# A change to a kernel

A Trainium2 kernel in raw Bass. Each change is traced through the code before it is run; then its result is given, and at the end why.

## The inputs

From the reference program:

~~~python
kernel_name = 'mk_xattn_ffn_d1_seqx_r8_d9a661'
~~~

The reference program's inputs, by name, type and shape:

~~~text
x: float32 [2, 512, 128]
ctx_1024: float32 [2, 32, 128]
L0_xattn_Wq: float32 [128, 128]
L0_xattn_Wk: float32 [128, 128]
L0_xattn_Wv: float32 [128, 128]
L0_xattn_Wo: float32 [128, 128]
L0_xattn_bo: float32 [128]
L0_ffn_centroids: float32 [8, 128]
L0_ffn_gamma: float32 [8, 128]
L0_ffn_beta: float32 [8, 128]
L0_ffn_W1: float32 [8, 512, 128]
L0_ffn_b1: float32 [8, 512]
L0_ffn_W2: float32 [8, 128, 512]
L0_ffn_b2: float32 [8, 128]
~~~

## The kernel

This version passes the check below. Parts that the changes do not touch are left out, as marked.

~~~python
from contextlib import ExitStack
import concourse.bass as bass
from concourse import mybir
F32 = mybir.dt.float32
BF16 = mybir.dt.bfloat16
I32 = mybir.dt.int32
ALU = mybir.AluOpType
ACT = mybir.ActivationFunctionType
X = mybir.AxisListType.X
P = 128
B, T, D = 2, 512, 128
TB = T // P
NT = B * TB
KV = 32
H, HD = 16, 8
HC = P // KV
C = H // HC
E, F = 8, 512
FC = F // P
EPS = 1e-5
SCALE = float(HD) ** -0.5
NEG = -1e37
NS = NT + E - 1
ROW = D + 4
# ... lines 25 to 40 stand in the diff
    ctx = ExitStack()
    with ctx:
        def sb(name, shape, dt=F32):
            return ctx.enter_context(nc.sbuf_tensor(name, shape, dt))
        def sem(name):
            return ctx.enter_context(nc.semaphore(name))
        xs = sb("xs", [P, NT, D])
        xts = sb("xts", [P, NT * P])
        pas = sb("pas", [P, PA_W])
        pbs = sb("pbs", [P, PB_W])
# ... lines 51 to 62 stand in the diff
        wo_ext = pbs[:, PB["wot"]:PB["wot"] + YW]
        desc = cfs[:, CF["desc"]:CF["desc"] + E]
        kblk = sb("kblk", [P, B, H, KV])
        ctx4 = sb("ctx4", [P, B, HC, KV])
        v4 = sb("v4", [P, B, C, VW])
        ms = sb("ms", [P, B, H * KV])
# ... lines 69 to 76 stand in the diff
        nm2 = sb("nm2", [P, B, TB, 2, H], BF16)
        nmt = sb("nmt", [2 * H, B, T], BF16)
        pt = sb("pt", [P, B, C, T])
        rden = sb("rden", [P, B, TB * C, HC])
        o = sb("o", [P, B, T])
        ot = sb("ot", [P, B, T])
# ... lines 83 to 96 stand in the diff
        onesf = sb("onesf", [P, E])
        end = sb("end", [P, 2, E])
        posn = sb("posn", [P, 2, NT, E])
        slot = sb("slot", [P, NT], I32)
        ge = sb("ge", [P, 5, NS + 1, E])
        es = sb("es", [P, 2, NS + 1])
        etab = sb("etab", [P, NS + 1], I32)
        gsel = sb("gsel", [P, NS + 1])
# ... lines 105 to 110 stand in the diff
        fb = sb("fb", [P, 2, D])
        alane = sb("alane", [P, LANES])
# ... lines 113 to 145 stand in the diff
            eng.wait_ge(s_t2, n + 1)
# ... lines 147 to 161 stand in the diff
                    load_tile(sp, i * 4 + j, j)
            for n in range(12, NS):
                load_tile(sp, n, n % LANES)
# ... lines 165 to 178 stand in the diff
                c0 = PA["ctx"] + b * KV
# ... lines 180 to 245 stand in the diff
                if n >= 3:
                    send(n - 3, (n - 3) % LANES)
            for j in range(LANES):
                pool.wait_ge(s_out[j], 16 * ((NS - 1 - j) // LANES + 1))
# ... lines 250 to 295 stand in the diff
        def _(dve):
            chain = [0]
            def link(ins):
                chain[0] += 1
                ins.then_inc(s_dve, 1)
                dve.wait_ge(s_dve, chain[0])
            def stats(b):
                dve.wait_ge(s_x[b], 16)
                for t in range(b * TB, (b + 1) * TB):
                    last = nc.vector.bn_stats(st[:, t, :], xs[:, t, :])
                link(last)
                for t in range(b * TB, (b + 1) * TB):
                    last = nc.vector.bn_aggr(mv[:, t, :], st[:, t, :])
                link(last)
# ... lines 310 to 330 stand in the diff
                    v4[:, b, :, 0:HC * HD], ps[:, 5, b * P:(b + 1) * P].rearrange("p (c n) -> p c n", c=C),
                    cfs[:, CF["vmask"]:CF["vmask"] + HC * HD].unsqueeze(1).to_broadcast([P, C, HC * HD]),
                    ALU.mult).then_inc(s_v4, 1)
            normalise(1)
# ... lines 335 to 342 stand in the diff
                nc.vector.tensor_tensor(nm2[:, b, :, 1, :], nm[:, b, :, :], nm2[:, b, :, 0, :],
# ... lines 344 to 350 stand in the diff
            head_max(1, 0)
            head_max(1, 1)
            shift_rows(0)
            head_max(1, 2)
            head_max(1, 3)
            split(1)
            shift_rows(1)
            for b in range(B):
                dve.wait_ge(s_pv, b + 1)
                pv = ps[:, 4:6, :].rearrange("p a (u n) -> p (a u) n", n=64)
                link(nc.vector.reciprocal(rden[:, b, :, :], pv[:, :, HC * HD:VW]))
                nc.vector.tensor_tensor(
                    o[:, b, :].rearrange("p (u h d) -> p u h d", h=HC, d=HD),
                    pv[:, :, 0:HC * HD].rearrange("p u (h d) -> p u h d", h=HC),
                    rden[:, b, :, :].unsqueeze(3).to_broadcast([P, TB * C, HC, HD]), ALU.mult).then_inc(s_o, 1)
                t = slice(b * TB, (b + 1) * TB)
                yb = 6 if b == 0 else 2
# ... lines 368 to 390 stand in the diff
            link(nc.vector.tensor_tensor_scan(end[:, 0, :], onesf[:, :], cnt[:, 1, :], 0.0, ALU.mult, ALU.add))
            link(nc.vector.tensor_tensor(end[:, 1, :], end[:, 0, :], cnt[:, 1, :], ALU.subtract))
            link(nc.vector.tensor_tensor(posn[:, 0, :, :], rank[:, 0:NT, :],
                                         end[:, 1, :].unsqueeze(1).to_broadcast([P, NT, E]), ALU.add))
# ... lines 395 to 405 stand in the diff
                                         end[:, 0, :].unsqueeze(1).to_broadcast([P, S1, E]), ALU.is_ge))
            link(nc.vector.tensor_reduce(es[:, 0, :], ge[:, 0, :, :], X, ALU.add))
            link(nc.vector.tensor_scalar(es[:, 1, :], es[:, 0, :], float(E - 1), None, ALU.min))
            nc.vector.tensor_copy(etab[:, :], es[:, 1, :]).then_inc(s_etab, 1)
            link(nc.vector.tensor_tensor(ge[:, 1, :, :], es[:, 1, :].unsqueeze(2).to_broadcast([P, S1, E]),
# ... lines 411 to 417 left out
            dve.wait_ge(s_bcast, 1)
            nc.vector.engine_nop().then_inc(s_t2, LANES)
            nc.vector.engine_nop().then_inc(s_fin, LANES)
            nc.vector.engine_nop().then_inc(s_sentout, LANES)
            nc.vector.engine_nop().then_inc(s_zts, CREDIT)
            nc.vector.engine_nop().then_inc(s_hs, CREDIT)
            def scale_shift(n, par):
                dve.wait_ge(s_zt, n + 1)
                nc.vector.tensor_scalar(zts[:, par, :], ps[:, 6 + par, 0:P], gsel[:, bass.ds(n, 1)],
# ... lines 427 to 435 stand in the diff
                dve.wait_ge(s_sentout, n + 1)
                nc.vector.tensor_tensor(fb[:, par, :], ps[:, 4 + par, 0:D],
                                        b2b[:, bass.ds(e, 1), :].rearrange("p a n -> p (a n)"),
                                        ALU.add).then_inc(s_fb, 1)
                dve.wait_ge(s_fb, n + 1)
                nc.vector.scalar_tensor_tensor(fin[:, lane, :], fb[:, par, :], alane[:, lane:lane + 1],
                                               t2[:, lane, :], ALU.mult, ALU.add).then_inc(s_fin, 1)
            scale_shift(0, 0)
            for s in range(2):
                scale_shift(s + 1, (s + 1) % 2)
                e = dve.value_load(etab[0:1, s:s + 1], min_val=0, max_val=E - 1)
                add_bias(s, s % 2, e)
            regs = [dve.alloc_register(name=f"dve_expert{k}") for k in range(6)]
            with dve.Fori(0, 3) as i:
                dve.load(regs, etab[0:1, bass.ds(i * 4, 6)])
                ee = [dve.snap(r, min_val=0, max_val=E - 1) for r in regs]
                for j in range(4):
                    s = i * 4 + 2 + j
                    scale_shift(s + 1, (j + 1) % 2)
                    add_bias(s, j % 2, ee[j + 2])
                    finish(i * 4 + j, j % 2, j, ee[j])
            ee = [dve.value_load(etab[0:1, n:n + 1], min_val=0, max_val=E - 1) for n in range(12, NS)]
            add_bias(NS - 1, (NS - 1) % 2, ee[2])
            for n in range(12, NS):
                finish(n, n % 2, n % LANES, ee[n - 12])
        @block.tensor
        def _(pe):
            mm = nc.tensor.matmul
# ... lines 464 to 509 stand in the diff
                n = b * C + c
                if n >= 2:
                    pe.wait_ge(s_exp, n - 1)
                pe.wait_ge(s_nmts, b + 1)
                bank = ps[:, 2 + c % 2, :]
                mm(bank, ms[:, b, c * P:(c + 1) * P], xnt[:, b * T:(b + 1) * T], start=True, stop=False)
                mm(bank[:, 0:KV], causal, identb[0:KV, 0:KV], start=False, stop=False)
                mm(bank, cbs[0:2 * H, CB["spread"] + c * P:CB["spread"] + (c + 1) * P], nmt[:, b, :],
                   start=False, stop=True).then_inc(s_st, 1)
            def weigh(b, c):
                pe.wait_ge(s_exp, b * C + c + 1)
                for k in range(TB):
                    u = k * C + c
                    last = mm(ps[:, 4 + u // 8, (u % 8) * 64:(u % 8) * 64 + VW], pt[:, b, c, k * P:(k + 1) * P],
# ... lines 524 to 545 stand in the diff
            scores(1, 2)
            scores(1, 3)
# ... lines 548 to 567 stand in the diff
                last = mm(rank[:, t + 1:, :], cbs[:, CB["ones"]:CB["ones"] + P],
                          oh[:, t:t + 1, :].to_broadcast([P, NT - t, E]), start=False, stop=t == NT - 1)
            last.then_inc(s_rank, 1)
            def turn(n, par, lane, seen):
# ... lines 572 to 587 stand in the diff
                for c in range(FC):
                    last = mm(ps[:, 4 + par, 0:D], hts[:, par, c * P:(c + 1) * P],
                              w2s[:, bass.ds(e, 1), c * D:(c + 1) * D].rearrange("p a n -> p (a n)"),
# ... lines 591 to 623 stand in the diff
    r = np.arange(P)
    cf[:, CF["ident"]:CF["ident"] + P] = np.eye(P)
    cf[:, CF["center"]:CF["center"] + P] = np.eye(P) - 1.0 / D
    cf[:, CF["hmask"]:CF["hmask"] + H] = r[:, None] // HD == np.arange(H)[None]
# ... lines 628 to 633 left out
    cb = np.zeros((P, CB_W), np.float32)
# ... lines 635 to 637 left out
    rows = np.arange(2 * H)[:, None] % H
# ... lines 639 to 641 left out
def kernel(x, ctx_1024, L0_xattn_Wq, L0_xattn_Wk, L0_xattn_Wv, L0_xattn_Wo, L0_xattn_bo, L0_ffn_centroids,
# ... lines 643 to 647 left out
    def a(v):
        return np.asarray(v)
    cf, cb = constants()
    arrays = {
        "x": np.ascontiguousarray(a(x)),
        "xt": np.ascontiguousarray(a(x).reshape(B * T, D).T),
        "pa": np.ascontiguousarray(np.concatenate([
# ... lines 655 to 664 stand in the diff
    nc = bacc.Bacc("TRN2", target_bir_lowering=False, num_devices=1)
    aps = [nc.dram_tensor(f"in_{k}", v.shape, mb.dt.from_np(v.dtype), kind="ExternalInput").ap()
           for k, v in arrays.items()]
    out = nc.dram_tensor("out", (B, T, D), mb.dt.float32, kind="ExternalOutput").ap()
# ... lines 669 to 671 left out
~~~

## The check

Each version is built for the chip and then run in the instruction-level simulator with its race detector on. The run must end, and the outputs must be finite and agree with the reference within bounds. A version can fail by a data race, a semaphore race, a deadlock, NaN or inf, wrong values, a read of memory that it has not written, or a refusal by the build. The simulator fills memory that was never written with NaN and refuses most reads of bytes that still belong to an earlier tile.

## Change 1, to the kernel above

~~~diff
--- before.py
+++ after.py
@@ -25,16 +25,17 @@
 LANES = 4
 VW = HC * HD + HC
 YW = D + E
+STOK = (0, 1, 5)
 NOBODY = 4096.0
 PA = dict(wk=0, ctx=128, wv=192, wq=320)
 PA_W = 448
-PB = dict(wo=0, wot=128, cen=256, gam=264, bet=272, bo=280)
-PB_W = 281
+PB = dict(wo=0, wot=128, cen=256, gam=264, bet=272, b1=280, bo=312)
+PB_W = 313
 CF = dict(ident=0, gap=128, center=136, hmask=264, vmask=280, ones=312, desc=316, token=324, expert=332, slot=340)
 CF_W = 356
 CB = dict(ident=0, before=128, ones=256, spread=384, causal=896)
 CB_W = 1024
-def xattn_moe(nc, x, xt, pa, pb, cf, cb, b12, w1, w2, out):
+def xattn_moe(nc, x, xt, pa, pb, cf, cb, b2, w1, w2, out):
     rows = nc.dram_tensor("dispatched", [NS * P, ROW], F32, kind="Internal").ap()
     out_rows = out.rearrange("b t d -> (b t) d")
     x_tiles = x.rearrange("b (t p) d -> b p t d", p=P)
@@ -51,12 +52,11 @@
         cfs = sb("cfs", [P, CF_W])
         cbw = sb("cbw", [P, CB_W], mybir.dt.uint16)
         cbs = cbw[:, :].bitcast(BF16)
-        b12s = sb("b12s", [1, E * F + E * D])
+        b2s = sb("b2s", [1, E * D])
         w1s = sb("w1s", [P, E, F])
         w2s = sb("w2s", [P, E, FC * D])
-        b12b = sb("b12b", [P, E * F + E * D])
-        b1b = b12b[:, 0:E * F].rearrange("p (e f) -> p e f", e=E)
-        b2b = b12b[:, E * F:].rearrange("p (e d) -> p e d", e=E)
+        b2b = sb("b2b", [P, E, D])
+        b1t = pbs[:, PB["b1"]:PB["b1"] + E * FC].rearrange("p (e c) -> p e c", e=E)
         ident = cfs[:, 0:P]
         identb = cbs[:, 0:P]
         identc = cfs[:, 0:YW]
@@ -69,8 +69,9 @@
         st = sb("st", [P, NT, 6])
         mv = sb("mv", [P, NT, 2])
         ve = sb("ve", [P, NT])
-        mhalf = sb("mhalf", [P, 2, NT])
+        sd = sb("sd", [P, NT])
         rs = sb("rs", [P, NT])
+        tiny = sb("tiny", [P, 4])
         xn = sb("xn", [P, NT, D])
         xnt = sb("xnt", [P, NT * P])
         nm = sb("nm", [P, B, TB, H])
@@ -83,14 +84,13 @@
         st2 = sb("st2", [P, NT, 6])
         mv2 = sb("mv2", [P, NT, 2])
         u2 = sb("u2", [P, B, 2, TB])
+        sd2 = sb("sd2", [P, B, 2, TB])
         r2 = sb("r2", [P, B, 2, TB])
-        nmr = sb("nmr", [P, B, 3, TB])
+        nmr = sb("nmr", [P, B, TB])
         mx = sb("mx", [P, NT])
         top = sb("top", [P, 3, B, TB, E])
         mx2 = sb("mx2", [P, NT])
         oh = sb("oh", [P, NT + 1, E], BF16)
-        sm = sb("sm", [P, NT])
-        al = sb("al", [P, 2, NT])
         pay = sb("pay", [P, NT, ROW])
         fill = sb("fill", [P, ROW])
         cnt = sb("cnt", [P, 2, E], I32)
@@ -105,6 +105,7 @@
         bsel = sb("bsel", [P, NS + 1])
         zl = sb("zl", [P, LANES, ROW])
         zts = sb("zts", [P, 2, P])
+        w1c = sb("w1c", [P, 2, F])
         hs = sb("hs", [P, 2, F])
         hts = sb("hts", [P, 2, F])
         t2 = sb("t2", [P, LANES, D])
@@ -113,33 +114,25 @@
         idx = sb("idx", [P, NS], I32)
         fin = sb("fin", [P, LANES, D])
         ps = ctx.enter_context(nc.psum_tensor("ps", [P, 8, 512], F32))
+        def sems(names):
+            return [sem(n) for n in names.split()]
         s_x = [sem(f"s_x{b}") for b in range(B)]
-        s_pa, s_pb, s_cf, s_cb, s_xt, s_b12, s_w1, s_w2 = [
-            sem(n) for n in ("s_pa", "s_pb", "s_cf", "s_cb", "s_xt", "s_b12", "s_w1", "s_w2")]
-        s_fill, s_prefill = sem("s_fill"), sem("s_prefill")
-        s_const, s_bcast, s_ctx4 = sem("s_const"), sem("s_bcast"), sem("s_ctx4")
-        s_kt, s_kblk, s_v4p, s_v4, s_vones = sem("s_kt"), sem("s_kblk"), sem("s_v4p"), sem("s_v4"), sem("s_vones")
-        s_cent, s_cents, s_woc, s_wocs = sem("s_cent"), sem("s_cents"), sem("s_woc"), sem("s_wocs")
-        s_m, s_ms = sem("s_m"), sem("s_ms")
-        s_ve, s_rs, s_xn, s_xnt, s_xnts = sem("s_ve"), sem("s_rs"), sem("s_xn"), sem("s_xnt"), sem("s_xnts")
-        s_xb = sem("s_xb")
-        s_stok, s_max, s_split, s_nmt, s_nmts = (
-            sem("s_stok"), sem("s_max"), sem("s_split"), sem("s_nmt"), sem("s_nmts"))
-        s_st, s_exp, s_pv, s_o, s_ot, s_ots, s_y = (
-            sem("s_st"), sem("s_exp"), sem("s_pv"), sem("s_o"), sem("s_ot"), sem("s_ots"), sem("s_y"))
-        s_mv2, s_mx, s_oh, s_sm, s_ex, s_al, s_nmr, s_paya, s_z = (
-            sem("s_mv2"), sem("s_mx"), sem("s_oh"), sem("s_sm"), sem("s_ex"), sem("s_al"), sem("s_nmr"),
-            sem("s_paya"), sem("s_z"))
-        s_rank, s_slot, s_etab, s_gsel, s_sent = (
-            sem("s_rank"), sem("s_slot"), sem("s_etab"), sem("s_gsel"), sem("s_sent"))
-        s_dve, s_pool = sem("s_dve"), sem("s_pool")
+        s_pa, s_pb, s_cf, s_cb, s_xt, s_b2, s_w1, s_w2, s_prefill = sems(
+            "s_pa s_pb s_cf s_cb s_xt s_b2 s_w1 s_w2 s_prefill")
+        s_fill, s_const, s_bcast, s_ctx4, s_kt, s_kblk, s_v4p, s_v4, s_vones = sems(
+            "s_fill s_const s_bcast s_ctx4 s_kt s_kblk s_v4p s_v4 s_vones")
+        s_cent, s_cents, s_woc, s_wocs, s_m, s_ms, s_xb = sems("s_cent s_cents s_woc s_wocs s_m s_ms s_xb")
+        s_ve, s_sd, s_xn, s_xnt, s_xnts = sems("s_ve s_sd s_xn s_xnt s_xnts")
+        s_stok, s_max, s_split, s_nmt, s_nmts = sems("s_stok s_max s_split s_nmt s_nmts")
+        s_st, s_exp, s_pv, s_o, s_ot, s_ots, s_y = sems("s_st s_exp s_pv s_o s_ot s_ots s_y")
+        s_mx, s_oh, s_u2, s_sd2, s_nmr, s_paya, s_z, s_rank, s_slot, s_etab, s_sent = sems(
+            "s_mx s_oh s_u2 s_sd2 s_nmr s_paya s_z s_rank s_slot s_etab s_sent")
         s_zl = [sem(f"s_zl{j}") for j in range(LANES)]
-        s_zt, s_zts, s_h, s_hs, s_ht, s_hts, s_f, s_fin, s_t2 = (
-            sem("s_zt"), sem("s_zts"), sem("s_h"), sem("s_hs"), sem("s_ht"), sem("s_hts"), sem("s_f"),
-            sem("s_fin"), sem("s_t2"))
-        s_fb, s_sentout = sem("s_fb"), sem("s_sentout")
-        s_yread = sem("s_yread")
+        s_zt, s_zts, s_w1c, s_h, s_hs, s_hts, s_f, s_fb, s_fin, s_t2, s_al = sems(
+            "s_zt s_zts s_w1c s_h s_hs s_hts s_f s_fb s_fin s_t2 s_al")
         s_out = [sem(f"s_out{j}") for j in range(LANES)]
+        s_sentout = sem("s_sentout")
+        s_dve, s_pool = sems("s_dve s_pool")
         CREDIT = 2
         block = ctx.enter_context(nc.Block())
         def load_tile(eng, n, lane):
@@ -147,15 +140,18 @@
             eng.dma_start(zl[:, lane, :], rows[bass.ds(n * P, P), :]).then_inc(s_zl[lane], 16)
         @block.sync
         def _(sp):
-            for b in range(B):
-                sp.dma_start(xs[:, b * TB:(b + 1) * TB, :], x_tiles[b]).then_inc(s_x[b], 16)
+            sp.dma_start(xs[:, 0:TB, :], x_tiles[0]).then_inc(s_x[0], 16)
             sp.dma_start(cfs[:, :], cf).then_inc(s_cf, 16)
+            sp.dma_start(xs[:, TB:, :], x_tiles[1]).then_inc(s_x[1], 16)
+            sp.dma_start(pbs[:, :], pb).then_inc(s_pb, 16)
+            sp.dma_start(xts[:, :], xt).then_inc(s_xt, 16)
             sp.dma_start(cbw[:, :], cb).then_inc(s_cb, 16)
-            sp.dma_start(xts[:, :], xt).then_inc(s_xt, 16)
+            sp.dma_start(b2s[:, :], b2).then_inc(s_b2, 16)
             sp.wait_ge(s_fill, 2)
             sp.dma_start(rows.rearrange("(s p) d -> p s d", p=P),
                          fill[:, :].unsqueeze(1).to_broadcast([P, NS, ROW])).then_inc(s_prefill, 16)
             sp.dma_start(w1s[:, :, :], w1).then_inc(s_w1, 16)
+            sp.dma_start(w2s[:, :, :], w2).then_inc(s_w2, 16)
             sp.wait_ge(s_sent, 16 * NT)
             with sp.Fori(0, 3) as i:
                 for j in range(4):
@@ -165,14 +161,10 @@
         @block.gpsimd
         def _(pool):
             chain = [0]
-            def link(ins):
-                chain[0] += 1
-                ins.then_inc(s_pool, 1)
-                pool.wait_ge(s_pool, chain[0])
-            nc.gpsimd.memset(mhalf[:, :, :], -0.5).then_inc(s_const, 1)
+            nc.gpsimd.memset(tiny[:, :], 1.0).then_inc(s_const, 1)
             nc.gpsimd.memset(fill[:, 0:ROW - 1], 0.0).then_inc(s_fill, 1)
             nc.gpsimd.memset(fill[:, ROW - 1:ROW], NOBODY).then_inc(s_fill, 1)
-            nc.gpsimd.memset(oh[:, NT, :], 0.0).then_inc(s_const, 1)
+            nc.gpsimd.memset(oh[:, NT, :], 0.0)
             nc.gpsimd.memset(onesf[:, :], 1.0).then_inc(s_const, 1)
             pool.wait_ge(s_pa, 16)
             for b in range(B):
@@ -180,66 +172,43 @@
                 last = nc.gpsimd.tensor_copy(ctx4[:, b, :, :],
                                              pas[:, c0:c0 + KV].unsqueeze(1).to_broadcast([P, HC, KV]))
             last.then_inc(s_ctx4, 1)
-            pool.wait_ge(s_const, 1)
-            for b in range(B):
-                t = slice(b * TB, (b + 1) * TB)
-                pool.wait_ge(s_ve, b + 1)
-                nc.gpsimd.tensor_tensor(rs[:, t], ve[:, t], mhalf[:, 0, t], ALU.pow).then_inc(s_rs, 1)
             pool.wait_ge(s_cf, 16)
             nc.gpsimd.tensor_copy(v4[:, :, :, HC * HD:].rearrange("p b c h -> p (b c) h"),
                                   cfs[:, CF["ones"]:CF["ones"] + HC].unsqueeze(1).to_broadcast([P, B * C, HC])
                                   ).then_inc(s_vones, 1)
-            pool.wait_ge(s_b12, 16)
-            nc.gpsimd.partition_broadcast(b12b[:, :], b12s[0:1, :], channels=P).then_inc(s_bcast, 1)
-            nc.gpsimd.tensor_copy(pay[:, :, D + 3:D + 4].rearrange("p t o -> p (t o)"),
-                                  cfs[:, CF["token"]:CF["token"] + NT]).then_inc(s_paya, 1)
-            for b in range(B):
-                t = slice(b * TB, (b + 1) * TB)
-                mean = mv2[:, t, 0]
-                var = mv2[:, t, 1]
-                pool.wait_ge(s_mv2, b + 1)
-                nc.gpsimd.tensor_scalar(u2[:, b, 0, :], var, 1.0, EPS, ALU.mult, ALU.add)
-                link(nc.gpsimd.tensor_scalar(u2[:, b, 1, :], var, 1.0 + EPS, EPS * EPS, ALU.mult, ALU.add))
-                link(nc.gpsimd.tensor_tensor(r2[:, b, :, :], u2[:, b, :, :], mhalf[:, :, 0:TB], ALU.pow))
-                link(nc.gpsimd.tensor_scalar(nmr[:, b, 0, :], r2[:, b, 1, :], -1.0, 1.0, ALU.mult, ALU.mult))
-                nc.gpsimd.tensor_tensor(nmr[:, b, 0, :], nmr[:, b, 0, :], mean, ALU.mult).then_inc(s_nmr, 1)
-                pool.wait_ge(s_mx, b + 1)
-                nc.gpsimd.tensor_tensor(sm[:, t], r2[:, b, 0, :], mx[:, t], ALU.mult).then_inc(s_sm, 1)
-                link(nc.gpsimd.tensor_scalar(nmr[:, b, 1, :], r2[:, b, 0, :], 1.0, 1.0, ALU.mult, ALU.add))
-                link(nc.gpsimd.tensor_tensor(nmr[:, b, 2, :], nmr[:, b, 1, :], r2[:, b, 1, :], ALU.mult))
-                nc.gpsimd.tensor_tensor(pay[:, t, D], nmr[:, b, 2, :], u2[:, b, 1, :], ALU.mult).then_inc(s_paya, 1)
-                nc.gpsimd.tensor_copy(pay[:, t, D + 1], mean).then_inc(s_paya, 1)
+            nc.gpsimd.tensor_copy(pay[:, :, D + 3], cfs[:, CF["token"]:CF["token"] + NT]).then_inc(s_paya, 1)
+            pool.wait_ge(s_b2, 16)
+            nc.gpsimd.partition_broadcast(b2b[:, :, :].rearrange("p e d -> p (e d)"), b2s[0:1, :],
+                                          channels=P).then_inc(s_bcast, 1)
             pool.wait_ge(s_prefill, 16)
             pool.wait_ge(s_slot, 1)
-            pool.wait_ge(s_paya, 1 + 2 * B)
-            pool.wait_ge(s_al, B)
-            pool.wait_ge(s_z, NT)
-            for t in range(NT):
-                nc.gpsimd.indirect_dma_start(
-                    out=rows, out_offset=bass.IndirectOffsetOnAxis(ap=slot[:, t:t + 1], axis=0),
-                    in_=pay[:, t, :], in_offset=None).then_inc(s_sent, 16)
+            for b in range(B):
+                pool.wait_ge(s_paya, 2 + b)
+                pool.wait_ge(s_z, (b + 1) * 2)
+                for t in range(b * TB, (b + 1) * TB):
+                    nc.gpsimd.indirect_dma_start(
+                        out=rows, out_offset=bass.IndirectOffsetOnAxis(ap=slot[:, t:t + 1], axis=0),
+                        in_=pay[:, t, :], in_offset=None).then_inc(s_sent, 16)
             def add_up(n, lane):
                 zrow = zl[:, lane, :]
                 pool.wait_ge(s_zl[lane], (n // LANES + 1) * 16)
                 pool.wait_ge(s_fin, n + 1)
                 pool.wait_ge(s_zt, n + 1)
+                pool.wait_ge(s_al, n + 1)
                 nc.gpsimd.tensor_copy(idx[:, n:n + 1], zrow[:, D + 3:D + 4]).then_inc(s_pool, 1)
-                nc.gpsimd.tensor_copy(alane[:, lane:lane + 1], zrow[:, D + 2:D + 3]).then_inc(s_pool, 1)
                 nc.gpsimd.tensor_scalar(t2[:, lane, :], zrow[:, 0:D], zrow[:, D:D + 1], zrow[:, D + 1:D + 2],
-                                        ALU.mult, ALU.add).then_inc(s_pool, 1)
-                chain[0] += 3
-                pool.wait_ge(s_pool, chain[0])
-                nc.gpsimd.engine_nop().then_inc(s_t2, 1)
+                                        ALU.mult, ALU.add).then_inc(s_t2, 1)
             def send(n, lane):
-                if n >= LANES - 1:
-                    m = n - (LANES - 1)
-                    pool.wait_ge(s_out[m % LANES], 16 * (m // LANES + 1))
-                    nc.gpsimd.engine_nop().then_inc(s_sentout, 1)
+                pool.wait_ge(s_pool, n + 1)
                 pool.wait_ge(s_fin, n + 1 + LANES)
                 nc.gpsimd.indirect_dma_start(
                     out=out_rows, out_offset=bass.IndirectOffsetOnAxis(ap=idx[:, n:n + 1], axis=0),
                     in_=fin[:, lane, :], in_offset=None, bounds_check=B * T - 1, oob_is_err=False
                 ).then_inc(s_out[lane], 16)
+                if 2 <= n < NS - 2:
+                    m = n - 2
+                    pool.wait_ge(s_out[m % LANES], 16 * (m // LANES + 1))
+                    nc.gpsimd.engine_nop().then_inc(s_sentout, 1)
             for n in range(NS + 3):
                 if n < NS:
                     add_up(n, n % LANES)
@@ -250,46 +219,73 @@
         @block.scalar
         def _(act):
             act.dma_start(pas[:, :], pa).then_inc(s_pa, 16)
-            act.dma_start(pbs[:, :], pb).then_inc(s_pb, 16)
-            act.dma_start(b12s[:, :], b12).then_inc(s_b12, 16)
-            act.dma_start(w2s[:, :, :], w2).then_inc(s_w2, 16)
+            act.wait_ge(s_const, 1)
+            nc.scalar.activation(tiny[:, 1:2], tiny[:, 0:1], ACT.Sqrt)
+            def std(b):
+                act.wait_ge(s_ve, b + 1)
+                t = slice(b * TB, (b + 1) * TB)
+                nc.scalar.activation(sd[:, t], ve[:, t], ACT.Sqrt).then_inc(s_sd, 1)
+            std(0)
             act.wait_ge(s_cent, 1)
-            nc.scalar.copy(cfs[:, CF["gap"]:CF["gap"] + E], ps[:, 6, 0:E]).then_inc(s_cents, 1)
-            for b in range(B):
-                act.wait_ge(s_m, b + 1)
-                nc.scalar.copy(ms[:, b, :], ps[:, b, :]).then_inc(s_ms, 1)
-                act.wait_ge(s_xnt, b + 1)
-                nc.scalar.copy(xnt[:, b * T:(b + 1) * T], ps[:, 2 + b, :]).then_inc(s_xnts, 1)
+            nc.scalar.copy(cfs[:, CF["gap"]:CF["gap"] + E], ps[:, 0, 0:E]).then_inc(s_cents, 1)
+            act.wait_ge(s_m, 1)
+            nc.scalar.copy(ms[:, 0, :], ps[:, 6, :]).then_inc(s_ms, 1)
+            act.wait_ge(s_xnt, 1)
+            nc.scalar.copy(xnt[:, 0:T], ps[:, 2, :]).then_inc(s_xnts, 1)
             act.wait_ge(s_woc, 1)
-            nc.scalar.copy(pbs[:, PB["cen"]:PB["cen"] + E], ps[:, 7, 0:E]).then_inc(s_wocs, 1)
+            nc.scalar.copy(pbs[:, PB["cen"]:PB["cen"] + E], ps[:, 1, 0:E]).then_inc(s_wocs, 1)
+            std(1)
+            act.wait_ge(s_m, 2)
+            nc.scalar.copy(ms[:, 1, :], ps[:, 7, :]).then_inc(s_ms, 1)
+            act.wait_ge(s_xnt, 2)
+            nc.scalar.copy(xnt[:, T:], ps[:, 3, :]).then_inc(s_xnts, 1)
             act.wait_ge(s_xt, 16)
             act.wait_ge(s_pb, 16)
             nc.scalar.activation(xts[:, :], xts[:, :], ACT.Identity, bias=pbs[:, PB["bo"]:PB["bo"] + 1]
                                  ).then_inc(s_xb, 1)
+            nc.scalar.activation(tiny[:, 2:3], tiny[:, 0:1], ACT.Exp)
             for b in range(B):
                 for c in range(C):
                     act.wait_ge(s_st, b * C + c + 1)
                     nc.scalar.activation(pt[:, b, c, :], ps[:, 2 + c % 2, :], ACT.Exp, scale=SCALE).then_inc(s_exp, 1)
+            nc.scalar.activation(tiny[:, 1:2], tiny[:, 0:1], ACT.Sqrt)
             for b in range(B):
                 act.wait_ge(s_ot, b + 1)
                 nc.scalar.copy(ot[:, b, :], ps[:, b, :]).then_inc(s_ots, 1)
+                act.wait_ge(s_u2, b + 1)
+                nc.scalar.activation(sd2[:, b, :, :], u2[:, b, :, :], ACT.Sqrt).then_inc(s_sd2, 1)
                 yb = 6 if b == 0 else 2
                 act.wait_ge(s_nmr, b + 1)
-                act.wait_ge(s_yread, b + 1)
-                for k in range(TB):
-                    t = b * TB + k
-                    y = ps[:, yb + k // 2, (k % 2) * 256:(k % 2) * 256 + D]
-                    nc.scalar.activation(pay[:, t, 0:D], y, ACT.Identity, scale=r2[:, b, 1, k:k + 1],
-                                         bias=nmr[:, b, 0, k:k + 1]).then_inc(s_z, 1)
-                act.wait_ge(s_sm, b + 1)
-                nc.scalar.activation(al[:, 0, b * TB:(b + 1) * TB], sm[:, b * TB:(b + 1) * TB], ACT.Exp,
-                                     scale=-1.0).then_inc(s_ex, 1)
+                for k in range(2):
+                    last = nc.scalar.activation(pay[:, b * TB + k, 0:D], ps[:, yb, k * 256:k * 256 + D], ACT.Identity,
+                                                scale=r2[:, b, 1, k:k + 1], bias=nmr[:, b, k:k + 1])
+                last.then_inc(s_z, 1)
+            nc.scalar.activation(tiny[:, 3:4], tiny[:, 0:1], ACT.Sigmoid)
+            act.wait_ge(s_etab, 1)
+            act.wait_ge(s_w1, 16)
+            def stage(n, par, lane, seen, e, later=True):
+                if later:
+                    act.wait_ge(s_h, n - 1)
+                nc.scalar.copy(w1c[:, par, :], w1s[:, bass.ds(e, 1), :].rearrange("p a n -> p (a n)")
+                               ).then_inc(s_w1c, 1)
+                act.wait_ge(s_zl[lane], seen * 16 + 16)
+                act.wait_ge(s_fin, n + 1)
+                nc.scalar.activation(alane[:, lane:lane + 1], zl[:, lane, D + 2:D + 3], ACT.Sigmoid).then_inc(s_al, 1)
             def relu(n, par):
-                act.wait_ge(s_ht, n + 1)
-                nc.scalar.activation(hts[:, par, :], ps[:, 2 + par, :], ACT.Relu).then_inc(s_hts, 1)
+                act.wait_ge(s_hs, n + 1 + CREDIT)
+                nc.scalar.activation(hts[:, par, :], hs[:, par, :], ACT.Relu).then_inc(s_hts, 1)
+            for n in range(2):
+                e = act.value_load(etab[0:1, n:n + 1], min_val=0, max_val=E - 1)
+                stage(n, n, n, 0, e, later=False)
+            regs = [act.alloc_register(name=f"act_expert{k}") for k in range(4)]
             with act.Fori(0, 3) as i:
+                act.load(regs, etab[0:1, bass.ds(i * 4 + 2, 4)])
+                ee = [act.snap(r, min_val=0, max_val=E - 1) for r in regs]
                 for j in range(4):
+                    stage(i * 4 + 2 + j, j % 2, (2 + j) % LANES, i + (2 + j) // LANES, ee[j])
                     relu(i * 4 + j, j % 2)
+            e = act.value_load(etab[0:1, NS - 1:NS], min_val=0, max_val=E - 1)
+            stage(NS - 1, 0, (NS - 1) % LANES, (NS - 1) // LANES, e)
             for n in range(12, NS):
                 relu(n, n % 2)
         @block.vector
@@ -310,21 +306,24 @@
                 t = slice(b * TB, (b + 1) * TB)
                 nc.vector.tensor_scalar(ve[:, t], mv[:, t, 1], EPS, None, ALU.add).then_inc(s_ve, 1)
             def normalise(b):
-                dve.wait_ge(s_rs, b + 1)
+                dve.wait_ge(s_sd, b + 1)
+                link(nc.vector.reciprocal(rs[:, b * TB:(b + 1) * TB], sd[:, b * TB:(b + 1) * TB]))
                 for t in range(b * TB, (b + 1) * TB):
                     last = nc.vector.tensor_scalar(xn[:, t, :], xs[:, t, :], mv[:, t, 0:1], rs[:, t:t + 1],
                                                    ALU.subtract, ALU.mult)
                 last.then_inc(s_xn, 1)
-            stats(0)
-            dve.wait_ge(s_cf, 16)
-            dve.wait_ge(s_kt, 1)
-            for b in range(B):
+            def spread_keys(b):
                 nc.vector.tensor_tensor(
                     kblk[:, b, :, :], ps[:, 4, b * KV:(b + 1) * KV].unsqueeze(1).to_broadcast([P, H, KV]),
                     cfs[:, CF["hmask"]:CF["hmask"] + H].unsqueeze(2).to_broadcast([P, H, KV]),
                     ALU.mult).then_inc(s_kblk, 1)
+            stats(0)
+            dve.wait_ge(s_cf, 16)
+            dve.wait_ge(s_kt, 1)
+            spread_keys(0)
+            normalise(0)
+            spread_keys(1)
             stats(1)
-            normalise(0)
             dve.wait_ge(s_v4p, 1)
             for b in range(B):
                 nc.vector.tensor_tensor(
@@ -335,8 +334,8 @@
             def head_max(b, k):
                 n = b * TB + k
                 dve.wait_ge(s_stok, n + 1)
-                return nc.vector.tensor_reduce(nm[:, b, k, :], ps[:, n % 2, :].rearrange("p (h k) -> p h k", h=H),
-                                               X, ALU.max, negate=True).then_inc(s_max, 1)
+                nc.vector.tensor_reduce(nm[:, b, k, :], ps[:, STOK[n % 3], :].rearrange("p (h k) -> p h k", h=H),
+                                        X, ALU.max, negate=True).then_inc(s_max, 1)
             def split(b):
                 dve.wait_ge(s_max, (b + 1) * TB)
                 link(nc.vector.tensor_copy(nm2[:, b, :, 0, :], nm[:, b, :, :]))
@@ -344,7 +343,8 @@
                                         ALU.subtract).then_inc(s_split, 1)
             def shift_rows(b):
                 dve.wait_ge(s_nmt, b + 1)
-                nc.vector.tensor_copy(nmt[:, b, :], ps[0:2 * H, 4 + b, 0:T // 2].bitcast(BF16)).then_inc(s_nmts, 1)
+                nc.vector.tensor_copy(nmt[:, b, :], ps[0:2 * H, 4, b * (T // 2):(b + 1) * (T // 2)].bitcast(BF16)
+                                      ).then_inc(s_nmts, 1)
             for k in range(TB):
                 head_max(0, k)
             split(0)
@@ -368,23 +368,40 @@
                 ys = ps[:, yb:yb + 2, :].rearrange("p a (t n) -> p (a t) n", t=2)
                 dve.wait_ge(s_y, b + 1)
                 for k in range(TB):
-                    nc.vector.bn_stats(st2[:, b * TB + k, :], ys[:, k, 0:D])
+                    last = nc.vector.bn_stats(st2[:, b * TB + k, :], ys[:, k, 0:D])
                 sc = ys[:, :, D:YW]
                 nc.vector.tensor_reduce(mx[:, t], sc, X, ALU.max).then_inc(s_mx, 1)
                 dve.wait_ge(s_mx, b + 1)
-                nc.vector.tensor_tensor(top[:, 0, b, :, :], sc, mx[:, t].unsqueeze(2).to_broadcast([P, TB, E]),
-                                        ALU.is_equal).then_inc(s_yread, 1)
-                dve.wait_ge(s_yread, b + 1)
-                for k in range(TB):
-                    last = nc.vector.bn_aggr(mv2[:, b * TB + k, :], st2[:, b * TB + k, :])
-                last.then_inc(s_mv2, 1)
+                for k in range(TB):
+                    nc.vector.bn_aggr(mv2[:, b * TB + k, :], st2[:, b * TB + k, :])
+                link(nc.vector.tensor_tensor(top[:, 0, b, :, :], sc, mx[:, t].unsqueeze(2).to_broadcast([P, TB, E]),
+                                             ALU.is_equal))
+                nc.vector.tensor_scalar(u2[:, b, 0, :], mv2[:, t, 1], EPS, None, ALU.add)
+                nc.vector.tensor_scalar(u2[:, b, 1, :], mv2[:, t, 1], 1.0 + EPS, EPS * EPS, ALU.mult,
+                                        ALU.add).then_inc(s_u2, 1)
                 descb = desc.unsqueeze(1).to_broadcast([P, TB, E])
                 link(nc.vector.tensor_tensor(top[:, 1, b, :, :], top[:, 0, b, :, :], descb, ALU.mult))
                 link(nc.vector.tensor_reduce(mx2[:, t], top[:, 1, b, :, :], X, ALU.max))
                 nc.vector.tensor_tensor(oh[:, t, :], descb, mx2[:, t].unsqueeze(2).to_broadcast([P, TB, E]),
                                         ALU.is_equal).then_inc(s_oh, 1)
+                dve.wait_ge(s_sd2, b + 1)
+                link(nc.vector.reciprocal(r2[:, b, :, :], sd2[:, b, :, :]))
+                nc.vector.scalar_tensor_tensor(nmr[:, b, :], mv2[:, t, 0], -1.0, r2[:, b, 1, :], ALU.mult,
+                                               ALU.mult).then_inc(s_nmr, 1)
+                def payload():
+                    for k in range(2, TB):
+                        last = nc.vector.tensor_scalar(pay[:, b * TB + k, 0:D], ys[:, k, 0:D],
+                                                       mv2[:, b * TB + k, 0:1], r2[:, b, 1, k:k + 1],
+                                                       ALU.subtract, ALU.mult)
+                    last.then_inc(s_z, 1)
+                    nc.vector.scalar_tensor_tensor(pay[:, t, D], r2[:, b, 0, :], 1.0, sd2[:, b, 1, :], ALU.add,
+                                                   ALU.mult)
+                    nc.vector.tensor_copy(pay[:, t, D + 1], mv2[:, t, 0])
+                    nc.vector.tensor_tensor(pay[:, t, D + 2], r2[:, b, 0, :], mx[:, t], ALU.mult).then_inc(s_paya, 1)
+                if b == 0:
+                    payload()
             dve.wait_ge(s_rank, 1)
-            dve.wait_ge(s_const, 3)
+            dve.wait_ge(s_const, 2)
             rank = ps[:, 5, 0:(NT + 1) * E].rearrange("p (t e) -> p t e", e=E)
             link(nc.vector.tensor_scalar(cnt[:, 0, :], rank[:, NT, :], float(P - 1), None, ALU.add))
             link(nc.vector.tensor_scalar(cnt[:, 1, :], cnt[:, 0, :], -P, None, ALU.bitwise_and))
@@ -395,11 +412,7 @@
             link(nc.vector.tensor_tensor(posn[:, 1, :, :], posn[:, 0, :, :], oh[:, 0:NT, :], ALU.mult))
             with nc.allow_low_precision("whole numbers below 2^11"):
                 nc.vector.tensor_reduce(slot[:, :], posn[:, 1, :, :], X, ALU.add).then_inc(s_slot, 1)
-            for b in range(B):
-                t = slice(b * TB, (b + 1) * TB)
-                dve.wait_ge(s_ex, b + 1)
-                link(nc.vector.tensor_scalar(al[:, 1, t], al[:, 0, t], 1.0, None, ALU.add))
-                nc.vector.reciprocal(pay[:, t, D + 2], al[:, 1, t]).then_inc(s_al, 1)
+            payload()
             S1 = NS + 1
             link(nc.vector.tensor_tensor(ge[:, 0, :, :],
                                          cfs[:, CF["slot"]:CF["slot"] + S1].unsqueeze(2).to_broadcast([P, S1, E]),
@@ -427,9 +440,10 @@
                                         bsel[:, bass.ds(n, 1)], ALU.mult, ALU.add).then_inc(s_zts, 1)
             def add_bias(n, par, e):
                 dve.wait_ge(s_h, n + 1)
-                nc.vector.tensor_tensor(hs[:, par, :], ps[:, par, :],
-                                        b1b[:, bass.ds(e, 1), :].rearrange("p a n -> p (a n)"),
-                                        ALU.add).then_inc(s_hs, 1)
+                nc.vector.tensor_tensor(hs[:, par, :].rearrange("p (c n) -> p c n", c=FC),
+                                        ps[:, par, :].rearrange("p (c n) -> p c n", c=FC),
+                                        b1t[:, bass.ds(e, 1), :].rearrange("p a c -> p (a c)").unsqueeze(2)
+                                        .to_broadcast([P, FC, P]), ALU.add).then_inc(s_hs, 1)
             def finish(n, par, lane, e):
                 dve.wait_ge(s_f, n + 1)
                 dve.wait_ge(s_t2, n + 1 + LANES)
@@ -464,46 +478,53 @@
             pe.wait_ge(s_pa, 16)
             mm(ps[:, 4, 0:B * KV], pas[:, 0:P], pas[:, PA["ctx"]:PA["ctx"] + B * KV],
                start=True, stop=True).then_inc(s_kt, 1)
+            pe.wait_ge(s_cf, 16)
+            pe.wait_ge(s_pb, 16)
+            mm(ps[:, 0, 0:E], cfs[:, CF["center"]:CF["center"] + P], pbs[:, PB["cen"]:PB["cen"] + E],
+               start=True, stop=True).then_inc(s_cent, 1)
+            def fold_keys(b):
+                pe.wait_ge(s_kblk, b + 1)
+                mm(ps[:, 6 + b, :], pas[:, PA["wq"]:PA["wq"] + P], kblk[:, b, :, :].rearrange("p h k -> p (h k)"),
+                   start=True, stop=True).then_inc(s_m, 1)
+            def turn_x(b):
+                pe.wait_ge(s_xn, b + 1)
+                for k in range(TB):
+                    last = nc.tensor.transpose(ps[:, 2 + b, k * P:(k + 1) * P], xn[:, b * TB + k, :], ident)
+                last.then_inc(s_xnt, 1)
+            fold_keys(0)
+            turn_x(0)
+            pe.wait_ge(s_cents, 1)
+            mm(ps[:, 1, 0:E], pbs[:, PB["wo"]:PB["wo"] + P], cfs[:, CF["gap"]:CF["gap"] + E],
+               start=True, stop=True).then_inc(s_woc, 1)
+            fold_keys(1)
             pe.wait_ge(s_ctx4, 1)
             for b in range(B):
-                last = mm(ps[:, 5, b * P:(b + 1) * P],
-                          ctx4[:, b, :, :].rearrange("p r k -> p (r k)"),
+                last = mm(ps[:, 5, b * P:(b + 1) * P], ctx4[:, b, :, :].rearrange("p r k -> p (r k)"),
                           pas[:, PA["wv"]:PA["wv"] + P], start=True, stop=True)
             last.then_inc(s_v4p, 1)
-            pe.wait_ge(s_cf, 16)
-            pe.wait_ge(s_pb, 16)
-            mm(ps[:, 6, 0:E], cfs[:, CF["center"]:CF["center"] + P], pbs[:, PB["cen"]:PB["cen"] + E],
-               start=True, stop=True).then_inc(s_cent, 1)
-            for b in range(B):
-                pe.wait_ge(s_kblk, b + 1)
-                mm(ps[:, b, :], pas[:, PA["wq"]:PA["wq"] + P], kblk[:, b, :, :].rearrange("p h k -> p (h k)"),
-                   start=True, stop=True).then_inc(s_m, 1)
-                pe.wait_ge(s_xn, b + 1)
-                for k in range(TB):
-                    last = nc.tensor.transpose(ps[:, 2 + b, k * P:(k + 1) * P], xn[:, b * TB + k, :], ident)
-                last.then_inc(s_xnt, 1)
-            pe.wait_ge(s_cents, 1)
-            mm(ps[:, 7, 0:E], pbs[:, PB["wo"]:PB["wo"] + P], cfs[:, CF["gap"]:CF["gap"] + E],
-               start=True, stop=True).then_inc(s_woc, 1)
             pe.wait_ge(s_cb, 16)
             causal = cbs[0:KV, CB["causal"]:CB["causal"] + P]
             def scores(b, k):
                 n = b * TB + k
+                bank = ps[:, STOK[n % 3], :]
                 pe.wait_ge(s_ms, b + 1)
                 pe.wait_ge(s_xnts, b + 1)
-                if n < 2:
-                    pe.wait_ge(s_ms, n + 1)
-                else:
-                    pe.wait_ge(s_max, n - 1)
-                last = mm(ps[:, n % 2, :], xnt[:, n * P:(n + 1) * P], ms[:, b, :], start=True, stop=k > 0)
+                if n == 1:
+                    pe.wait_ge(s_wocs, 1)
+                if n == 2:
+                    pe.wait_ge(s_v4, B)
+                if n >= 3:
+                    pe.wait_ge(s_max, n - 2)
+                last = mm(bank, xnt[:, n * P:(n + 1) * P], ms[:, b, :], start=True, stop=k > 0)
                 if k == 0:
-                    last = mm(ps[:, n % 2, :].rearrange("p (c n) -> p c n", c=C), identb[0:KV, :],
+                    last = mm(bank.rearrange("p (c n) -> p c n", c=C), identb[0:KV, :],
                               causal.unsqueeze(1).to_broadcast([KV, C, P]), start=False, stop=True)
                 last.then_inc(s_stok, 1)
             def shift_cols(b):
                 pe.wait_ge(s_split, b + 1)
                 for k in range(TB):
-                    last = nc.tensor.transpose(ps[0:2 * H, 4 + b, k * 64:(k + 1) * 64].bitcast(BF16),
+                    c0 = b * (T // 2) + k * 64
+                    last = nc.tensor.transpose(ps[0:2 * H, 4, c0:c0 + 64].bitcast(BF16),
                                                nm2[:, b, k, :, :].rearrange("p a h -> p (a h)"), identb)
                 last.then_inc(s_nmt, 1)
             def scores_t(b, c):
@@ -524,22 +545,27 @@
                               v4[:, b, c, :], start=True, stop=True)
                 if c == C - 1:
                     last.then_inc(s_pv, 1)
-            def project(b):
+            def y_of(b, k):
+                return ps[:, (6 if b == 0 else 2) + k // 2, (k % 2) * 256:(k % 2) * 256 + YW]
+            def residual(b):
+                for k in range(TB):
+                    mm(y_of(b, k), xts[:, (b * TB + k) * P:(b * TB + k + 1) * P], identc, start=k % 2 == 0,
+                       stop=False, skip_group_check=True)
+            def turn_o(b):
                 pe.wait_ge(s_o, b + 1)
                 for k in range(TB):
                     last = nc.tensor.transpose(ps[:, b, k * P:(k + 1) * P], o[:, b, k * P:(k + 1) * P], ident)
                 last.then_inc(s_ot, 1)
-                yb = 6 if b == 0 else 2
-                pe.wait_ge(s_xb, 1)
-                pe.wait_ge(s_wocs, 1)
+            def project(b):
                 pe.wait_ge(s_ots, b + 1)
                 for k in range(TB):
-                    y = ps[:, yb + k // 2, (k % 2) * 256:(k % 2) * 256 + YW]
-                    mm(y, xts[:, (b * TB + k) * P:(b * TB + k + 1) * P], identc, start=True, stop=False)
-                    last = mm(y, ot[:, b, k * P:(k + 1) * P], wo_ext, start=False, stop=True)
+                    last = mm(y_of(b, k), ot[:, b, k * P:(k + 1) * P], wo_ext, start=False, stop=True,
+                              skip_group_check=True)
                 last.then_inc(s_y, 1)
-            for k in range(TB):
+            for k in range(3):
                 scores(0, k)
+            turn_x(1)
+            scores(0, 3)
             scores(1, 0)
             scores(1, 1)
             shift_cols(0)
@@ -548,20 +574,25 @@
             for c in range(C):
                 scores_t(0, c)
             shift_cols(1)
-            pe.wait_ge(s_v4, B)
+            pe.wait_ge(s_xb, 1)
+            pe.wait_ge(s_ms, B)
+            residual(0)
             pe.wait_ge(s_vones, 1)
             pe.wait_ge(s_nmts, B)
             for c in range(C):
                 scores_t(1, c)
                 weigh(0, c)
+            turn_o(0)
+            weigh(1, 0)
+            weigh(1, 1)
             project(0)
-            pe.wait_ge(s_o, 1)
-            for c in range(C):
-                weigh(1, c)
+            weigh(1, 2)
+            weigh(1, 3)
+            residual(1)
+            turn_o(1)
             project(1)
             pe.wait_ge(s_oh, B)
-            pe.wait_ge(s_const, 3)
-            pe.wait_ge(s_o, B)
+            pe.wait_ge(s_const, 2)
             rank = ps[:, 5, 0:(NT + 1) * E].rearrange("p (t e) -> p t e", e=E)
             mm(rank, cbs[:, CB["before"]:CB["before"] + P], oh[:, :, :], start=True, stop=False)
             for t in range(NT):
@@ -572,16 +603,14 @@
                 pe.wait_ge(s_zl[lane], seen * 16 + 16)
                 pe.wait_ge(s_zts, n + 1)
                 nc.tensor.transpose(ps[:, 6 + par, 0:P], zl[:, lane, 0:D], ident).then_inc(s_zt, 1)
-            def first(n, par, e):
+            def first(n, par):
+                pe.wait_ge(s_w1c, n + 1)
                 pe.wait_ge(s_zts, n + 1 + CREDIT)
                 pe.wait_ge(s_hs, n + 1)
-                mm(ps[:, par, :], zts[:, par, :], w1s[:, bass.ds(e, 1), :].rearrange("p a n -> p (a n)"),
-                   start=True, stop=True).then_inc(s_h, 1)
-            def turn_h(n, par):
-                pe.wait_ge(s_hs, n + 1 + CREDIT)
                 for c in range(FC):
-                    last = nc.tensor.transpose(ps[:, 2 + par, c * P:(c + 1) * P], hs[:, par, c * P:(c + 1) * P], ident)
-                last.then_inc(s_ht, 1)
+                    last = mm(ps[:, par, c * P:(c + 1) * P], w1c[:, par, c * P:(c + 1) * P], zts[:, par, :],
+                              start=True, stop=True)
+                last.then_inc(s_h, 1)
             def second(n, par, e):
                 pe.wait_ge(s_hts, n + 1)
                 pe.wait_ge(s_fin, n + 1 + LANES - 2)
@@ -591,33 +620,25 @@
                               start=c == 0, stop=c == FC - 1)
                 last.then_inc(s_f, 1)
             pe.wait_ge(s_etab, 1)
-            pe.wait_ge(s_w1, 16)
             pe.wait_ge(s_w2, 16)
             turn(0, 0, 0, 0)
             turn(1, 1, 1, 0)
-            e = pe.value_load(etab[0:1, 0:1], min_val=0, max_val=E - 1)
-            first(0, 0, e)
+            first(0, 0)
             turn(2, 0, 2, 0)
-            e = pe.value_load(etab[0:1, 1:2], min_val=0, max_val=E - 1)
-            first(1, 1, e)
-            turn_h(0, 0)
-            regs = [pe.alloc_register(name=f"pe_expert{k}") for k in range(6)]
+            first(1, 1)
+            regs = [pe.alloc_register(name=f"pe_expert{k}") for k in range(4)]
             with pe.Fori(0, 3) as i:
-                pe.load(regs, etab[0:1, bass.ds(i * 4, 6)])
+                pe.load(regs, etab[0:1, bass.ds(i * 4, 4)])
                 ee = [pe.snap(r, min_val=0, max_val=E - 1) for r in regs]
                 for j in range(4):
                     s = i * 4 + 2 + j
                     turn(s + 1, (j + 1) % 2, (3 + j) % LANES, i + (3 + j) // LANES)
-                    first(s, j % 2, ee[j + 2])
-                    turn_h(s - 1, (j + 1) % 2)
+                    first(s, j % 2)
                     second(s - 2, j % 2, ee[j])
             ee = [pe.value_load(etab[0:1, n:n + 1], min_val=0, max_val=E - 1) for n in range(12, NS)]
-            first(14, 0, ee[2])
-            turn_h(13, 1)
-            second(12, 0, ee[0])
-            turn_h(14, 0)
-            second(13, 1, ee[1])
-            second(14, 0, ee[2])
+            first(NS - 1, 0)
+            for n in range(12, NS):
+                second(n, n % 2, ee[n - 12])
 def constants():
     import numpy as np
     cf = np.zeros((P, CF_W), np.float32)
@@ -655,10 +676,10 @@
             a(L0_xattn_Wk).T, a(ctx_1024).reshape(B * KV, D).T, a(L0_xattn_Wv).T, a(L0_xattn_Wq)], axis=1)),
         "pb": np.ascontiguousarray(np.concatenate([
             a(L0_xattn_Wo), a(L0_xattn_Wo).T, a(L0_ffn_centroids).T, a(L0_ffn_gamma).T, a(L0_ffn_beta).T,
-            a(L0_xattn_bo)[:, None]], axis=1)),
+            a(L0_ffn_b1).reshape(E * FC, P).T, a(L0_xattn_bo)[:, None]], axis=1)),
         "cf": cf,
         "cb": cb,
-        "b12": np.ascontiguousarray(np.concatenate([a(L0_ffn_b1).reshape(1, -1), a(L0_ffn_b2).reshape(1, -1)], axis=1)),
+        "b2": np.ascontiguousarray(a(L0_ffn_b2).reshape(1, -1)),
         "w1": np.ascontiguousarray(a(L0_ffn_W1).transpose(2, 0, 1)),
         "w2": np.ascontiguousarray(a(L0_ffn_W2).reshape(E, D, FC, P).transpose(3, 0, 2, 1).reshape(P, E, FC * D)),
     }
~~~

### Trace

**Step 1. Hunks in order.**
- Constants: STOK = (0, 1, 5), `b1` in `pb`, PB_W 313.
- Buffers: b12s/b12b/mhalf/sm/al go; b2s, b2b, sd, sd2, tiny and w1c come in. Semaphores are regrouped.
- SP: DMA order changes, w2 moves to SP.
- Pool: all pow work goes. s_const counts 2, the scatter is split by batch, add_up and send change their waits.
- ACT: Sqrt for deviations, new banks 0, 1, 6, 7, `stage` (w1c, alane), and `relu` reads hs in SBUF.
- DVE: reciprocals, `spread_keys`, three score banks, `payload`, add_bias with b1t.
- PE: reordered prologue, both shift_cols in bank 4, `residual`, `first` through w1c, turn_h gone.
- Host: b1 goes into `pb`, b2 alone.

**Step 2. Early banks.** Cent uses bank 0, woc bank 1, fold_keys 6 and 7, turn_x 2 and 3, kt 4, v4p 5. Scores n=0 on bank 0 follows `pe.wait_ge(s_cents, 1)`; n=1 waits s_wocs 1; n=2 on bank 5 waits s_v4 2; n=3..7 wait s_max n-2, so the read of n-3 is finished. No overlap.

**Step 3. Does shift_cols(1) hit bank 4 while shift_rows(0) reads it?** It waits s_split 2. DVE issues shift_rows(0) before head_max(1,2), head_max(1,3) and split(1), whose linked copy holds it back. The s_split wait closes this. weigh(0,c) on banks 4 and 5 follows s_nmts 2, after every head_max.

**Step 4. Written bits in `residual`.** Bank 6: k=0 has start=True and clears the bank's bits; k=1 has start=False at column 256 and overwrites because its bits are clear. project then accumulates with start=False. The Trainium skill's PSUM page gives this idiom for disjoint columns. residual(0) waits s_ms 2 for banks 6 and 7. residual(1) on banks 2 and 3 comes after weigh(1,3), which waited s_exp 8. weigh(1,0) comes after turn_o(0) waited s_o 1.

**Step 5. ACT and DVE on y.** ACT reads k=0,1 in bank yb after s_nmr; DVE's payload reads k=2,3 in bank yb+1. DVE's whole-bank reads precede s_nmr. These are different banks. The later payload() call sees b=1 by closure, as intended.

**Step 6. Can s_z reach 2 with the wrong increments?** ACT's b=1 increment needs s_nmr 2, after DVE's payload(0). DVE's b=1 payload needs s_sd2 2, after ACT's b=0 increment. The pairs are ordered. s_paya has one Pool increment (token copy) and two from DVE; Pool waits 2 first. DVE's second increment has no printed wait on the token copy, so 2 could on paper be met by the two DVE increments. The token copy does sit earlier on the waiting Pool queue and its work is far earlier in time. This stays a secondary suspicion.

**Step 7. Return credits.** `send` increments s_sentout for n=2..12, which is 11, plus 4 credits = 15. finish(14) asks for 15. finish(n) needs the output of n-4, counted at send(n-2). No deadlock.

**Step 8. alane and zl.** ACT writes alane for n after s_fin n+1, which is finish(n-4). DVE reads it after s_t2, and Pool waited s_al n+1 before that increment. The reload of zl also rests on s_t2, after s_zt and s_al. Both close.

**Step 9. w1c.** stage(n) waits s_h n-1, so first(n-2) has finished with that half. first(n) waits s_w1c n+1. Closed.

**Step 10. hs: who protects the half read by relu(n-2) from add_bias(n)?** The removed turn_h ran on PE, and turn_h(n-2) was issued before first(n), so s_h n+1 covered the reuse. Now the reader is ACT: `nc.scalar.activation(hts[:, par, :], hs[:, par, :], ACT.Relu)`. The writer, add_bias, has only `dve.wait_ge(s_h, n + 1)`.

First reuse, n=2, hs[:, 0, :]. ACT order: stage(0), stage(1), stage(2), relu(0). stage(2) first copies w1c and increments s_w1c to 3, then waits for s_zl[2] and s_fin 3, runs the Sigmoid, and only then comes relu(0).

PE: first(2) needs s_w1c 3, s_zts 5 and s_hs 3. The last is 2 credits plus add_bias(0), the writer of the data, not its reader. In the loop PE issues turn(3), first(2), then second(0); s_hts 1 is awaited only in second(0), after first(2). So s_h reaches 3 without relu(0).

DVE: scale_shift(3) waits s_zt 4, from turn(3), which needs s_zts and zl[3] only. Then add_bias(2) waits s_h 3 and writes hs[:, 0, :]. finish(0), which would imply second(0) and relu(0), is issued after add_bias(2). Nothing orders relu(0)'s read before this write.

**Step 11. Middle trip, n=6.** Before add_bias(6) DVE has done finish(3), implying relu(3). first(6) needs w1c 7 from stage(6), which ACT issues before relu(4). relu(4) reads hs[:, 0, :], which add_bias(6) writes. Last, n=14: first(14) needs stage(14)'s copy, issued before relu(12); add_bias(14) follows finish(11). The same gap is there on every trip.

**Step 12. hts.** relu(n) overwrites what second(n-2) reads. In the loop, stage(n+2) waits s_fin n+3, which is 4 plus finish(0..n-2), so it closes for n up to 12. For relu(13), the last s_fin wait is 15, finish(10), and s_hs 16 comes from add_bias(13), issued before finish(11). second(11) is issued after first(13). Nothing orders it before relu(13). relu(14) against second(12) is open too.

**Step 13. Other checks.** b1t has 32 columns reshaped to E by FC, and hidden units now lie on partitions, matching w1c as the stationary operand: [P, FC, P] broadcasts agree. tiny has column 0 set to 1.0 before ACT reads it under s_const 1. The oh memset precedes onesf, whose increment brings s_const to 2. Buffer growth is small, since b12b's 20 KiB per partition shrinks to 4.

**Step 14. Weighing.** The missing order between relu(n-2) and add_bias(n) on hs holds on every schedule as an unordered pair, starting at n=2; the hts tail adds another. The s_paya count is weaker. No deadlock was found. The race detector should report the SBUF conflict on hs.

Verdict before the run: it fails with a data race (chance of passing: 6 in 100).

### Result

The version failed with a semaphore race.

~~~text
SemaphoreRace: Pool (I-137) waits for semaphore $149 s_paya >= 2, which can be met by Pool (I-131) (incremented it to 1) and also by DVE (I-729) (incremented it to 3): on hardware the wait may pass after either.
~~~

## Trying a fix

Step 6 names this fault: the Pool wait `s_paya >= 2` may count DVE's two `payload` increments without Pool's token copy, I-131. DVE must see that copy first. Steps 10 and 12 found further missing orders, on `hs` and the `hts` tail; the patch closes these too.

~~~diff
--- before.py
+++ after.py
@@ -288,4 +288,5 @@
             stage(NS - 1, 0, (NS - 1) % LANES, (NS - 1) // LANES, e)
             for n in range(12, NS):
+                act.wait_ge(s_f, n - 1)
                 relu(n, n % 2)
         @block.vector
@@ -398,4 +399,5 @@
                                                    ALU.mult)
                     nc.vector.tensor_copy(pay[:, t, D + 1], mv2[:, t, 0])
+                    dve.wait_ge(s_paya, b + 1)
                     nc.vector.tensor_tensor(pay[:, t, D + 2], r2[:, b, 0, :], mx[:, t], ALU.mult).then_inc(s_paya, 1)
                 if b == 0:
@@ -467,7 +469,9 @@
                     s = i * 4 + 2 + j
                     scale_shift(s + 1, (j + 1) % 2)
+                    dve.wait_ge(s_hts, s - 1)
                     add_bias(s, j % 2, ee[j + 2])
                     finish(i * 4 + j, j % 2, j, ee[j])
             ee = [dve.value_load(etab[0:1, n:n + 1], min_val=0, max_val=E - 1) for n in range(12, NS)]
+            dve.wait_ge(s_hts, NS - 2)
             add_bias(NS - 1, (NS - 1) % 2, ee[2])
             for n in range(12, NS):
~~~

DVE's increments of `s_paya` now follow the token copy and each other, so the increment to 3 follows both counted ones. `s_hts` at n-1 means that relu(n-2) has read `hs`; `s_f` at n-1 frees `hts`. Each wait needs only work issued earlier, so no cycle is expected: relu(n-2) needs finish(n-4) at most. The main risk is another hidden race in this large change, which keeps the chance below certainty. Chance of passing: 77 in 100.

The patched version passed the check.

The run confirms that no fault remains which the check reports; the patched version was not run on a chip. The patch cures the `s_paya` fault by ordering DVE's increments behind the token copy. It gives up overlap: `payload` may wait for Pool, and `add_bias` for the Relu two tiles back. The `s_f` wait adds nothing for `relu(12)`, which step 12 already closes. No run tested the `s_hts` and `s_f` hunks alone.

## Why change 1 failed

A count names no source. An increment left out of a wait's count is safe when it is ordered after the wait or after the increments that the wait counted. The second `payload` was ordered after the slot reduction, but neither after Pool's wait nor after the token copy.

Before the change all five increments of `s_paya` came from Pool, and `pool.wait_ge(s_paya, 1 + 2 * B)` counted them all, so no other set could meet it.

Harm on a chip is possible but not run. The scatter's DMA reads the token column, and a wait met by two DVE counts does not show it written. The Trainium skill's GPSIMD page says that a Pool instruction's completion gates what waits on its semaphore. Yet the copy is issued long before, and behind it come a broadcast and several waits, so an actual overtaking looks unlikely.

The trace in hindsight. Step 6 reached the fault: "2 could on paper be met by the two DVE increments". It then set it aside because the copy's "work is far earlier in time", and step 14 called it "weaker". Time is no order. Pool's `s_paya` wait precedes the scatter, hence every expert tile, so it is met before any `hs` access. Step 14's forecast that the detector would report the conflict on `hs`, and with it the verdict of a data race, named the wrong report.

The `s_z` half of step 6 holds: `s_nmr` and `s_sd2` order those increments.

Steps 10 and 12 stand on the printed code, though no run reported them. The patched version has neither gap: `add_bias` of tile n from 2 on follows `relu(n-2)` through `s_hts`, and each Relu after the loop follows `second(n-2)` through `s_f`.

To carry over. When a change lets two engines increment one semaphore, list every set of increments that can reach each waited count. Each increment outside the intended set that can stand in for one of that set must be ordered, by a wait or by its engine's own order, after the wait or after the increments of that set. Being issued much earlier does not exclude a set.
